# A change to a kernel

A Trainium2 kernel in raw Bass. Each change is traced through the code before it is run; then its result is given, and at the end why.

## The inputs

From the reference program:

~~~python
kernel_name = 'mk_conv_seq_d4_conv_nhwc256_c668d7'
~~~

The reference program's inputs, by name, type and shape:

~~~text
x: float32 [2, 64, 64, 256]
L0_conv_ln1_w: float32 [256]
L0_conv_ln1_b: float32 [256]
L0_conv_qkv_w: float32 [768, 256]
L0_conv_qkv_b: float32 [768]
L0_conv_proj_w: float32 [256, 256]
L0_conv_proj_b: float32 [256]
L0_conv_ln2_w: float32 [256]
L0_conv_ln2_b: float32 [256]
L0_conv_fc1_w: float32 [1024, 256]
L0_conv_fc1_b: float32 [1024]
L0_conv_fc2_w: float32 [256, 1024]
L0_conv_fc2_b: float32 [256]
L1_conv_w1: float32 [2, 8, 32, 32]
L1_conv_b1: float32 [2, 8, 32]
L1_conv_w2: float32 [2, 8, 32, 32]
L1_conv_b2: float32 [2, 8, 32]
L2_conv_qkv_w: float32 [256, 768]
L2_conv_qkv_b: float32 [768]
L2_conv_proj_w: float32 [256, 256]
L2_conv_proj_b: float32 [256]
L2_conv_n1_w: float32 [256]
L2_conv_n1_b: float32 [256]
L2_conv_n2_w: float32 [256]
L2_conv_n2_b: float32 [256]
L2_conv_mlp_w1: float32 [256, 512]
L2_conv_mlp_b1: float32 [512]
L2_conv_mlp_w2: float32 [512, 256]
L2_conv_mlp_b2: float32 [256]
L3_conv_gn_scale: float32 [256]
L3_conv_gn_bias: float32 [256]
L3_conv_w_qkv: float32 [256, 768]
L3_conv_w_out: float32 [256, 256]
L3_conv_b_out: float32 [256]
~~~

## The kernel

This version passes the check below. Parts that the changes do not touch are left out, as marked.

~~~python
import math
from contextlib import ExitStack
import numpy as np
import concourse.bass as bass
from concourse import mybir
F32 = mybir.dt.float32
F16 = mybir.dt.float16
BF16 = mybir.dt.bfloat16
ALU = mybir.AluOpType
ACT = mybir.ActivationFunctionType
AX = mybir.AxisListType
P = 128
B, H, W, C = 2, 64, 64, 256
T = B * H * W
GT = 512
# ... lines 16 to 18 left out
PR, PC = 8, 16
LN_EPS = 1e-5
OPERAND_SCALE = 16.0
PROB_SCALE = 1024.0
FREE = 1
class Phase:
# ... lines 25 to 32 left out
        for sem in self.used:
# ... lines 34 to 36 left out
    def sb(self, name, shape, dt=F32):
        return self.stack.enter_context(self.nc.sbuf_tensor(f"{self.name}_{name}", shape, dt))
    def ps(self, name, shape, dt=F32):
        return self.stack.enter_context(self.nc.psum_tensor(f"{self.name}_{name}", shape, dt))
    def sem(self, name):
        self.used.append(self.stack.enter_context(self.nc.semaphore(f"{self.name}_{name}")))
        return self.used[-1]
    def sems(self, name, n):
        return [self.sem(f"{name}{k}") for k in range(n)]
# ... lines 46 to 50 left out
class Chain:
    def __init__(self, eng, sem, start=0):
        self.eng, self.sem, self.start, self.n = eng, sem, start, 0
    def step(self, ins):
        ins.then_inc(self.sem, 1)
        self.n += 1
    def settle(self):
        self.eng.wait_ge(self.sem, self.start + self.n)
    def link(self, ins):
        self.step(ins)
        self.settle()
def row(ap):
    return ap.rearrange("(o n) -> o n", o=1).broadcast_to([P, ap.shape[0]])
def front_phase(nc, name, kind, x, ident, w_qkv, b_qk, b_v, gamma, beta, qk_out, v_out, heads,
                q_patches, group_affine=None, xn_out=None):
    hd = C // heads
    vw = 2 * hd + 1
    V_UNITS, QK_UNITS = 2, 4
    UNITS = V_UNITS + QK_UNITS
    with Phase(nc, name) as ph:
        idt = ph.sb("ident", [P, P])
# ... lines 72 to 95 left out
        consts = ph.sem("consts")
        bias_ready = ph.sem("bias_ready")
# ... lines 98 to 117 left out
        block = ph.block()
# ... lines 119 to 125 left out
        def _(sp):
# ... lines 127 to 148 left out
            for dst, src in loads:
                sp.dma_start(dst, src).then_inc(weights_in, 16)
# ... lines 151 to 163 left out
        def _(pool):
            pool.sem_inc(qk_lo, FREE)
            pool.memset(eps[:, :], LN_EPS).then_inc(consts, 1)
            for u in range(2):
                v = vs[u][:, :, :].rearrange("p t (h f) -> p (t h) f", f=vw)
                pool.memset(v[:, :, hd:hd + 1], OPERAND_SCALE).then_inc(consts, 1)
            with pool.Fori(0, GROUPS // 2) as i:
                for u in range(2):
                    g = 2 * i + u
                    for m in range(QK_UNITS):
                        pool.wait_ge(qk_hi, QK_UNITS * g + m + 1)
                        pool.tensor_tensor(qks[u][:, m, 1, :], lin[:, m, :], qks[u][:, m, 0, :],
                                           ALU.subtract).then_inc(qk_lo, 1)
        @block.tensor
        def _(pe):
# ... lines 179 to 204 left out
        def _(act):
            act.sem_inc(xt_ready, FREE)
            for u in range(2):
                act.sem_inc(qk_stored[u], FREE)
            act.wait_ge(weights_in, 16 * len(loads))
            act.wait_ge(consts, 3)
            if b_qk is not None:
                act.mul(qkb[:, :], qkb[:, :], OPERAND_SCALE).then_inc(bias_ready, 1)
                act.mul(vb[:, :], vb[:, :], OPERAND_SCALE).then_inc(bias_ready, 1)
                act.wait_ge(bias_ready, 2)
            with act.Fori(0, GROUPS // 2) as i:
                for u in range(2):
                    g = 2 * i + u
                    if kind == "layer":
                        act.wait_ge(var_ready, g + 1)
                        act.activation(std[:, :], mv[:, :, 1], ACT.Sqrt, bias=eps[:, :]).then_inc(std_ready, 1)
                    if kind == "arsinh":
                        steps = Chain(act, act_steps, 2 * g)
# ... lines 223 to 225 left out
                        act.activation(root[:, :, :], root[:, :, :], ACT.Sqrt, bias=1.0).then_inc(root_ready, 1)
# ... lines 227 to 229 left out
                    for c in range(CH):
# ... lines 231 to 233 left out
                        else:
                            ins = act.activation(xT[:, c, :], tp[c][:, :], ACT.Identity,
                                                 bias=bcol[:, c:c + 1], scale=gcol[:, c:c + 1])
# ... lines 237 to 239 left out
                    for m in range(QK_UNITS):
                        act.wait_ge(mm_ready, UNITS * g + V_UNITS + m + 1)
                        bank = mm[V_UNITS + m]
                        bias = qkb[:, m:m + 1] if b_qk is not None else 0.0
# ... lines 244 to 248 left out
                        act.activation(high, src, ACT.Identity, bias=bias, scale=OPERAND_SCALE).then_inc(qk_hi, 1)
        @block.vector
        def _(dve):
            dve.sem_inc(xn_ready, FREE)
            for u in range(2):
                dve.sem_inc(xn_stored[u], FREE)
            for u in range(2):
                dve.sem_inc(v_stored[u], FREE)
            if b_qk is not None:
                dve.wait_ge(bias_ready, 2)
            dve.wait_ge(consts, 3)
            own = {"layer": 2, "arsinh": 1, "group": 1}[kind] + 2 * V_UNITS
            with dve.Fori(0, GROUPS // 2) as i:
                for u in range(2):
                    g = 2 * i + u
                    steps = Chain(dve, dve_steps, own * g)
# ... lines 265 to 267 left out
                    if kind == "layer":
# ... lines 269 to 278 left out
                        for t in range(TPG):
                            last = dve.tensor_scalar(xn[u][:, t, :], x_in[u][:, t, :], mv[:, t, 0:1],
                                                     rstd[:, t:t + 1], ALU.subtract, ALU.mult)
                    if kind == "arsinh":
                        steps.link(dve.scalar_tensor_tensor(aux[:, :, :], x_in[u][:, :, :], -1.0, x_in[u][:, :, :],
                                                            ALU.mult, ALU.max))
                        dve.wait_ge(root_ready, g + 1)
                        dve.tensor_tensor(aux[:, :, :], aux[:, :, :], root[:, :, :], ALU.add).then_inc(sum_ready, 1)
                        dve.wait_ge(log_ready, g + 1)
                        last = dve.tensor_tensor(xn[u][:, :, :], aux[:, :, :], root[:, :, :], ALU.mult)
                    if kind == "group":
                        a = ab[u][:, 0:1, :].broadcast_to([P, TPG, C])
                        b = ab[u][:, 1:2, :].broadcast_to([P, TPG, C])
                        steps.link(dve.tensor_tensor(aux[:, :, :], x_in[u][:, :, :], a, ALU.mult))
                        last = dve.tensor_tensor(xn[u][:, :, :], aux[:, :, :], b, ALU.add)
                    last.then_inc(xn_ready, 1)
                    dve.wait_ge(xn_ready, g + 1 + FREE)
                    dve.sem_inc(x_used[u], 1)
                    dve.wait_ge(v_stored[u], 16 * i + FREE)
                    for k in range(V_UNITS):
                        dve.wait_ge(mm_ready, UNITS * g + k + 1)
                        src = mm[k][:, :].rearrange("p (t c) -> p t c", c=C)
                        dst = vlin[:, k, :].rearrange("p (t c) -> p t c", c=C)
                        if b_qk is not None:
                            bias = vb[:, :].rearrange("p (o c) -> p o c", o=1).broadcast_to([P, 2, C])
                            ins = dve.scalar_tensor_tensor(dst, src, OPERAND_SCALE, bias, ALU.mult, ALU.add)
                        else:
                            ins = dve.tensor_scalar(dst, src, OPERAND_SCALE, None, ALU.mult)
                        steps.link(ins)
                        whole = vlin[:, k, :].rearrange("p (h f) -> p h f", f=hd)
                        parts = vs[u][:, 2 * k:2 * k + 2, :].rearrange("p t (h f) -> p (t h) f", f=vw)
                        steps.link(dve.tensor_copy(parts[:, :, 0:hd], whole))
                        last = dve.tensor_tensor(parts[:, :, hd + 1:vw], whole, parts[:, :, 0:hd], ALU.subtract)
                    last.then_inc(v_split, 1)
                    dve.wait_ge(v_split, g + 1)
                    assert steps.n == own
def global_attention_phase(nc, name, qk, v, ident, out, heads, scale):
    S = H * W
    hd = C // heads
    vw = 2 * hd + 1
    assert 2 * hd == P
    QB = S // GT
    KT = S // P
    QT = GT // P
# ... lines 323 to 335 stand in the diff
    def lows(kt):
        n = sum(by_pool(x) for x in range(kt + 1))
        return kt + 1 - n, n
    D_LOWS, P_LOWS = lows(KT - 1)
    with Phase(nc, name) as ph:
        idf = ph.sb("ident", [P, P])
        id16 = ph.sb("ident16", [P, P], F16)
        q_hl = [ph.sb(f"q_hl{u}", [P, S], F16) for u in range(2)]
        q_hm = [ph.sb(f"q_hm{u}", [P, S], F16) for u in range(2)]
        k_hh = [ph.sb(f"k_hh{u}", [P, S], F16) for u in range(2)]
        k_ll = [ph.sb(f"k_ll{u}", [P, S], F16) for u in range(2)]
        k_lc = [ph.sb(f"k_lc{u}", [P, S], F16) for u in range(2)]
        vt = [ph.sb(f"v{u}", [P, KT, vw], F16) for u in range(2)]
        o_head = [ph.sb(f"o{u}", [P, S // P, hd]) for u in range(2)]
        part_max = ph.sb("part_max", [P, QT, KC])
        neg_max = ph.sb("neg_max", [P, QT])
        max_cols = ph.sb("max_cols", [P, QT, P], F16)
        shift = ph.sb("shift", [P, 1])
        p32 = [ph.sb(f"p32_{k}", [P, GT]) for k in range(4)]
        p_hi = [ph.sb(f"p_hi{k}", [P, GT], F16) for k in range(4)]
        p_lo = [ph.sb(f"p_lo{k}", [P, GT], F16) for k in range(4)]
        o_low = ph.sb("o_low", [P, QT, hd])
        o_sum = ph.sb("o_sum", [P, QT, hd])
        rden = ph.sb("rden", [P, QT])
        st = [ph.ps(f"st{k}", [P, GT]) for k in range(4)]
        mx = [ph.ps(f"mx{k}", [P, 512]) for k in range(2)]
        o_ps = ph.ps("o_ps", [P, 2, 512])
# ... lines 363 to 365 left out
        consts = ph.sem("consts")
        head_loaded = ph.sems("head_loaded", 2)
        st_ready = ph.sem("st_ready")
        exp_done = ph.sem("exp_done")
# ... lines 370 to 379 left out
        head_stored = ph.sems("head_stored", 2)
        block = ph.block()
        LOADS = 8
        @block.sync
        def _(sp):
            def load(n, u):
# ... lines 386 to 394 left out
                for dst, src in parts:
                    sp.dma_start(dst, src).then_inc(head_loaded[u], 16)
# ... lines 397 to 399 left out
            for n in range(HEADS):
# ... lines 401 to 403 left out
                sp.dma_start(out[b * S:(b + 1) * S, h * hd:(h + 1) * hd].rearrange("(t p) f -> p t f", p=P),
                             o_head[u][:, :, :]).then_inc(head_stored[u], 16)
                if n + 2 <= HEADS:
                    load(n + 2, u)
            for u in range(2):
                sp.wait_ge(head_stored[u], 16 * (HEADS // 2) + FREE)
        @block.gpsimd
        def _(pool):
            pool.sem_inc(low_pool, FREE)
            with pool.Fori(0, HEADS // 2) as a:
                for u in range(2):
                    with pool.Fori(0, QB) as qb:
                        j = a * (2 * QB) + u * QB + qb
                        for kt in range(KT):
                            if by_pool(kt):
                                pool.wait_ge(exp_done, j * KT + kt + 5)
                                pool.tensor_tensor(p_lo[kt % 4][:, :], p32[kt % 4][:, :], p_hi[kt % 4][:, :],
                                                   ALU.subtract).then_inc(low_pool, 1)
        @block.tensor
        def _(pe):
# ... lines 424 to 437 left out
            def values(j, kt, u):
                d, p = lows(kt)
                if by_pool(kt):
                    pe.wait_ge(low_pool, j * P_LOWS + p + FREE)
                else:
                    pe.wait_ge(low_dve, j * D_LOWS + d + LOW_START)
                if kt == 0:
                    pe.wait_ge(block_out, j + FREE)
                for tq in range(QT):
                    o = o_ps[:, tq // 2, (tq % 2) * vw:(tq % 2 + 1) * vw]
                    pe.matmul(o, p_hi[kt % 4][:, tq * P:(tq + 1) * P], vt[u][:, kt, :],
                              start=(kt == 0 and tq % 2 == 0), stop=(kt == KT - 1), skip_group_check=True)
                    last = pe.matmul(o[:, 0:hd + 1], p_lo[kt % 4][:, tq * P:(tq + 1) * P], vt[u][:, kt, 0:hd + 1],
                                     start=False, stop=(kt == KT - 1), skip_group_check=True)
                if kt == KT - 1:
                    last.then_inc(block_done, 1)
            def scores(base, kt, u, q0):
                pe.wait_ge(exp_done, base + kt + 1)
                pe.matmul(st[kt % 4][:, :], k_hh[u][:, kt * P:(kt + 1) * P],
                          q_hl[u][:, bass.ds(q0, GT)], start=True, stop=False)
                pe.matmul(st[kt % 4][:, :], k_lc[u][:, kt * P:(kt + 1) * P],
                          q_hm[u][:, bass.ds(q0, GT)], start=False, stop=True).then_inc(st_ready, 1)
# ... lines 460 to 472 left out
            pe.wait_ge(consts, 5)
# ... lines 474 to 487 left out
        def _(act):
            act.sem_inc(exp_done, 4)
            act.wait_ge(consts_in, 16)
            act.activation(id16[:, :], idf[:, :], ACT.Copy).then_inc(consts, 1)
            act.wait_ge(consts, 5)
            with act.Fori(0, HEADS // 2) as a:
                for u in range(2):
                    with act.Fori(0, QB) as qb:
                        j = a * (2 * QB) + u * QB + qb
                        for kt in range(KT):
# ... lines 498 to 504 left out
                            act.activation(p32[kt % 4][:, :], st[kt % 4][:, :], ACT.Exp, bias=shift[:, :],
                                           scale=exp_scale)
                            act.activation(p_hi[kt % 4][:, :], st[kt % 4][:, :], ACT.Exp, bias=shift[:, :],
                                           scale=exp_scale).then_inc(exp_done, 1)
        @block.vector
        def _(dve):
            dve.sem_inc(low_dve, LOW_START)
            for u in range(2):
                dve.sem_inc(head_stored[u], FREE)
            dve.sem_inc(block_out, FREE)
            OWN = 4
# ... lines 516 to 519 left out
            def max_to_cols(mj, steps):
                dve.wait_ge(mx_read, (mj + 1) * UNITS)
                steps.link(dve.tensor_reduce(neg_max[:, :], part_max[:, :, :], AX.X, ALU.max, negate=True))
                steps.link(dve.tensor_scalar(max_cols[:, :, hd], neg_max[:, :], 1.0 / STAT, None, ALU.mult))
                dve.scalar_tensor_tensor(max_cols[:, :, hd + 1], neg_max[:, :], 1.0 / STAT, max_cols[:, :, hd],
                                         ALU.mult, ALU.subtract).then_inc(cols_ready, 1)
            def rows_to_q(mj, u, q0):
                dve.wait_ge(rows_ready, mj + 1)
                dve.tensor_copy(q_hm[u][hd:P, bass.ds(q0, GT)], row_ps[hd:P, :]).then_inc(q_ready, 1)
            def low(j, kt):
                if by_pool(kt):
                    return
                dve.wait_ge(exp_done, j * KT + kt + 5)
                dve.tensor_tensor(p_lo[kt % 4][:, :], p32[kt % 4][:, :], p_hi[kt % 4][:, :],
                                  ALU.subtract).then_inc(low_dve, 1)
            def attend(a, j, u, qb, u_next, q_next):
                steps = Chain(dve, dve_steps, 2 + OWN * j)
# ... lines 537 to 545 left out
                sums = o_ps[:, :, 0:2 * vw].rearrange("p b (t f) -> p b t f", f=vw)
# ... lines 547 to 550 left out
                den = rden[:, :].rearrange("p (t o) -> p t o", o=1).broadcast_to([P, QT, hd])
                dve.wait_ge(head_stored[u], 16 * a + FREE)
                dve.tensor_tensor(o_head[u][:, bass.ds(qb * QT, QT), :], o_sum[:, :, :], den,
                                  ALU.mult).then_inc(block_out, 1)
# ... lines 555 to 557 left out
            dve.memset(max_cols[:, :, :], 0.0).then_inc(consts, 1)
            dve.memset(shift[:, :], math.log(PROB_SCALE)).then_inc(consts, 1)
            dve.wait_ge(zeroed, 2)
            for u in range(2):
                dve.memset(k_lc[u][hd:hd + 2, :], STAT).then_inc(consts, 1)
            dve.wait_ge(consts, 5)
            for k in range(UNITS):
                reduce_unit(0, k)
            max_to_cols(0, Chain(dve, dve_steps, 0))
# ... lines 567 to 572 left out
PATCHES = (H // PR) * (W // PC)
MASKED = -1e30
def window(k):
    wr, wc = PR + k - 1, PC + k - 1
    rows = P // wc
    return wr, wc, rows, -(-wr // rows)
def patch_origin(t, k):
    half = k // 2
    r, c = PR * (t // (W // PC)), PC * (t % (W // PC))
    wr, wc, _, _ = window(k)
    return r, c, min(max(r - half, 0), H - wr), min(max(c - half, 0), W - wc)
def neighbour_masks(k):
    wr, wc, _, _ = window(k)
    out = np.full((3, 3, PR, PC, wr, wc), MASKED, np.float32)
    for vr, tr in enumerate((0, 1, H // PR - 1)):
        for vc, tc in enumerate((0, 1, W // PC - 1)):
            r0, c0, kr0, kc0 = patch_origin(tr * (W // PC) + tc, k)
            for r in range(PR):
                a = min(max(r0 + r - k // 2, 0), H - k) - kr0
                for c in range(PC):
                    b = min(max(c0 + c - k // 2, 0), W - k) - kc0
                    out[vr, vc, r, c, a:a + k, b:b + k] = 0.0
    return (out.reshape(9, P, wr * wc).view(np.uint32) >> 16).astype(np.uint16)
def local_attention_phase(nc, name, qk, v, ident, masks, out, heads, k, scale):
    S = H * W
    hd = C // heads
    vw = 2 * hd + 1
    assert 4 * hd == P
    wr, wc, cr, NC = window(k)
# ... lines 602 to 609 stand in the diff
    with Phase(nc, name) as ph:
        idt = ph.sb("ident", [P, P])
        idb = ph.sb("identb", [P, P], BF16)
        mask = ph.sb("mask", [P, 9, keys], BF16)
        q4 = [ph.sb(f"q{u}", [P, S], F16) for u in range(2)]
# ... lines 615 to 635 stand in the diff
        exp_done = ph.sem("exp_done")
        pt_ready = ph.sem("pt_ready")
# ... lines 638 to 649 stand in the diff
                b, h = n // heads, n % heads
                toks = slice(b * S, (b + 1) * S)
                flat = lambda x: x[:, :, :].rearrange("p r c -> p (r c)")
                for x in range(2):
                    sp.dma_start(q4[u][2 * hd * x:2 * hd * (x + 1), :],
                                 qk[0, h, :, :, toks].rearrange("s d n -> (s d) n")).then_inc(head_loaded[u], 16)
                for x in range(4):
                    sp.dma_start(flat(k4[u])[hd * x:hd * (x + 1), :],
                                 qk[1, h, x // 2, :, toks]).then_inc(head_loaded[u], 16)
            def load_v(b, x):
                img = v[b * S:(b + 1) * S, x * HG * vw:(x + 1) * HG * vw].rearrange("(r c) f -> r c f", c=W)
                for t in range(PATCHES):
                    _, _, r0, c0 = patch_origin(t, k)
                    for ch in range(NC):
# ... lines 664 to 680 stand in the diff
                    load_head(n + 2, u)
                if (n + 1) % HG == 0 and n + 1 + heads - HG < B * heads:
                    load_v(n // heads + 1, n % heads // HG)
            for u in range(2):
                sp.wait_ge(head_stored[u], 16 * (B * heads // 2) + FREE)
        def bodies(eng):
            with eng.Fori(0, B) as b:
# ... lines 688 to 812 stand in the diff
    FT = w1.shape[1] // P if mlp else 0
    with Phase(nc, name) as ph:
        idt = ph.sb("ident", [P, P])
        wp = ph.sb("wp", [P, CH, C])
        bp = ph.sb("bp", [P, C])
        a_in = [ph.sb(f"a{u}", [P, TPG, C]) for u in range(2)]
        x_in = [ph.sb(f"x{u}", [P, TPG, C]) for u in range(2)]
        res = ph.sb("res", [P, TPG, C])
        y = [ph.sb(f"y{u}", [P, TPG, C]) for u in range(2)]
        aT = ph.sb("aT", [P, CH, GT])
        xn = ph.sb("xn", [P, TPG, C])
        aux = ph.sb("aux", [P, TPG, C])
        root = ph.sb("root", [P, TPG, C])
        res2 = ph.sb("res2", [P, TPG, C])
        stats = ph.sb("stats", [P, TPG, 6])
        mv = ph.sb("mv", [P, TPG, 2])
        std = ph.sb("std", [P, TPG])
        rstd = ph.sb("rstd", [P, TPG])
        eps = ph.sb("eps", [P, 1])
        tp = [ph.ps(f"tp{c}", [P, GT]) for c in range(CH)]
        op = [ph.ps(f"op{c}", [P, 512]) for c in range(2)]
        fp = [ph.ps(f"fp{c}", [P, 512]) for c in range(2)]
        if mlp:
            gcol, bcol = ph.sb("gamma", [P, CH]), ph.sb("beta", [P, CH])
            w1s, b1s = ph.sb("w1", [P, CH, FT * P]), ph.sb("b1", [P, FT])
# ... lines 838 to 841 left out
        consts = ph.sem("consts")
        loaded = ph.sems("loaded", 2)
# ... lines 844 to 863 left out
        out_ready = ph.sem("out_ready")
        stored = ph.sems("stored", 2)
        block = ph.block()
# ... lines 867 to 877 left out
        def _(sp):
# ... lines 879 to 886 left out
            def store(g, u):
                sp.wait_ge(out_ready, g + 1 + FREE)
# ... lines 889 to 892 left out
            for dst, src in loads:
                sp.dma_start(dst, src).then_inc(weights_in, 16)
# ... lines 895 to 910 left out
        def _(pool):
            pool.wait_ge(weights_in, 16 * len(loads))
            pool.memset(eps[:, :], LN_EPS).then_inc(consts, 1)
            for i, u, g in groups(pool):
                pool.wait_ge(loaded[u], 16 * (1 + n_x) * (i + 1))
                pool.wait_ge(y_ready, g + FREE)
                pool.tensor_tensor(res[:, :, :], x_in[u][:, :, :],
                                   bp[:, :].rearrange("p (o c) -> p o c", o=1).broadcast_to([P, TPG, C]),
                                   ALU.add).then_inc(res_ready, 1)
                if mlp:
                    pool.wait_ge(y_ready, g + 1 + FREE)
                    pool.wait_ge(out_ready, g + FREE)
                    pool.tensor_tensor(res2[:, :, :], y[u][:, :, :],
                                       b2s[:, :].rearrange("p (o c) -> p o c", o=1).broadcast_to([P, TPG, C]),
                                       ALU.add).then_inc(res2_ready, 1)
        @block.tensor
        def _(pe):
            pe.wait_ge(weights_in, 16 * len(loads))
            def turn(src, done):
                for c in range(CH):
                    for t in range(TPG):
                        last = pe.transpose(tp[c][:, t * P:(t + 1) * P], src[:, t, c * P:(c + 1) * P], idt[:, :])
                    last.then_inc(done, 1)
# ... lines 934 to 941 left out
            for i, u, g in groups(pe):
# ... lines 943 to 946 left out
                pe.wait_ge(out_ready, g + FREE)
# ... lines 948 to 963 left out
        def _(act):
            act.sem_inc(xt_ready if mlp else at_ready, FREE)
            act.wait_ge(weights_in, 16 * len(loads))
            act.wait_ge(consts, 1)
            for i, u, g in groups(act):
                for c in range(CH):
                    act.wait_ge(a_turned, CH * g + c + 1)
                    act.activation(aT[:, c, :], tp[c][:, :], ACT.Copy).then_inc(at_ready, 1)
                if not mlp:
                    continue
                if kind == "layer":
                    act.wait_ge(var_ready, g + 1)
                    act.activation(std[:, :], mv[:, :, 1], ACT.Sqrt, bias=eps[:, :]).then_inc(std_ready, 1)
                else:
                    steps = Chain(act, act_steps, 2 * g)
                    act.wait_ge(y_ready, g + 1 + FREE)
                    steps.link(act.activation(root[:, :, :], y[u][:, :, :], ACT.Square))
                    act.activation(root[:, :, :], root[:, :, :], ACT.Sqrt, bias=1.0).then_inc(root_ready, 1)
# ... lines 982 to 984 left out
                for c in range(CH):
                    act.wait_ge(x_turned, CH * g + c + 1)
                    act.activation(xT[:, c, :], tp[c][:, :], ACT.Identity, bias=bcol[:, c:c + 1],
                                   scale=gcol[:, c:c + 1]).then_inc(xt_ready, 1)
# ... lines 989 to 992 left out
        def _(dve):
# ... lines 994 to 999 left out
            for i, u, g in groups(dve):
                steps = Chain(dve, dve_steps, own * g)
# ... lines 1002 to 1040 left out
def group_stats_phase(nc, name, x, ident, ones_blocks, scale, bias, affine):
    PER = GROUPS // B
    with Phase(nc, name) as ph:
        idt = ph.sb("ident", [P, P])
        ones = ph.sb("ones", [P, P])
        sc = ph.sb("scale", [P, CH])
        bi = ph.sb("bias", [P, CH])
# ... lines 1048 to 1057 left out
        sums = ph.ps("sums", [P, 512])
        consts_in = ph.sem("consts_in")
        consts = ph.sem("consts")
# ... lines 1061 to 1069 left out
        block = ph.block()
        @block.sync
        def _(sp):
            for dst, src in ((idt[:, :], ident), (ones[:, :], ones_blocks), (sc[:, :], scale), (bi[:, :], bias)):
                sp.dma_start(dst, src).then_inc(consts_in, 16)
            for g in range(GROUPS):
                u = g % 2
                if g >= 2:
                    sp.wait_ge(turned, CH * (g - 1))
                sp.dma_start(x_in[u][:, :, :], x[g * GT:(g + 1) * GT].rearrange("(t p) c -> p t c", p=P)).then_inc(loaded[u], 16)
            sp.wait_ge(ab_ready, 1)
            with nc.allow_non_contiguous_dma(reason="512 values a token group"):
                for g in range(GROUPS):
                    for k in range(2):
                        for c in range(CH):
                            sp.dma_start(affine[g, k, c * P:(c + 1) * P].rearrange("(p o) -> p o", o=1),
                                         ab[:, g // PER, c, k:k + 1]).then_inc(stored, 16)
            sp.wait_ge(stored, 16 * 2 * CH * GROUPS)
        @block.gpsimd
        def _(pool):
            pool.memset(eps[:, :], LN_EPS).then_inc(consts, 1)
        @block.tensor
        def _(pe):
            pe.wait_ge(consts_in, 64)
            for g in range(GROUPS):
                u = g % 2
                pe.wait_ge(loaded[u], 16 * (g // 2 + 1))
                if g >= 2:
                    pe.wait_ge(counted, CH * (g - 1))
                for c in range(CH):
                    for t in range(TPG):
                        last = pe.transpose(tp[CH * u + c][:, t * P:(t + 1) * P], x_in[u][:, t, c * P:(c + 1) * P], idt[:, :])
                    last.then_inc(turned, 1)
            n = B * CH
            flat = lambda v: v[:, :, :].rearrange("p b c -> p (b c)")
            for k, src in enumerate((mean, dev)):
                pe.wait_ge(to_sum, k + 1)
                pe.matmul(sums[:, k * n:(k + 1) * n], ones[:, :], flat(src), start=True, stop=True).then_inc(summed, 1)
        @block.scalar
        def _(act):
            act.wait_ge(consts, 1)
            act.wait_ge(to_sum, 3)
            act.activation(var[:, :, :], var[:, :, :], ACT.Sqrt, bias=eps[:, :]).then_inc(std_ready, 1)
        @block.vector
        def _(dve):
            steps = Chain(dve, steps_done)
# ... lines 1116 to 1138 left out
            biases = bi[:, :].rearrange("p (o c) -> p o c", o=1).broadcast_to([P, B, CH])
# ... lines 1140 to 1153 left out
    both = lambda m: np.kron(np.eye(B), m).astype(np.float32)
    ph = 2 * np.pi * np.outer(n, U0 + v) / H
# ... lines 1156 to 1170 left out
def w_transform_phase(nc, name, x, matrix, out, residual=None):
    inverse = residual is not None
    STEPS = H // FEW
    with Phase(nc, name) as ph:
# ... lines 1175 to 1184 left out
        block = ph.block()
# ... lines 1186 to 1192 left out
        def _(sp):
            def load(i, u):
                if inverse:
                    sp.dma_start(x_in[u][:, :, :], packed(x, i, u)).then_inc(loaded[u], 16)
                for b in range(B):
                    dst = (r_in if inverse else x_in)[u][b * W:(b + 1) * W, :, :]
# ... lines 1199 to 1218 left out
        def _(pe):
            pe.wait_ge(m_loaded, 16)
            with pe.Fori(0, STEPS // 2) as i:
                for u in range(2):
                    pe.wait_ge(loaded[u], per * (i + 1))
                    for k in range(2):
                        pe.matmul(pr[2 * u + k][:, :], m[:, :], x_in[u][:, 2 * k:2 * k + 2, :].rearrange("p n c -> p (n c)"),
                                  start=True, stop=True).then_inc(done, 1)
        @block.vector
        def _(dve):
            for u in range(2):
                dve.sem_inc(stored[u], FREE)
            with dve.Fori(0, STEPS // 2) as i:
                for u in range(2):
                    dve.wait_ge(stored[u], 16 * n_out * i + FREE)
                    for k in range(2):
                        part = lambda t: t[u][:, 2 * k:2 * k + 2, :].rearrange("p n c -> p (n c)")
                        dve.wait_ge(done, 2 * (2 * i + u) + k + 1)
                        if inverse:
                            ins = dve.tensor_tensor(part(y), pr[2 * u + k][:, :], part(r_in), ALU.add)
                        else:
                            ins = dve.tensor_copy(part(y), pr[2 * u + k][:, :])
                        ins.then_inc(copied, 1)
def frequency_phase(nc, name, a, ident, fwd_h, inv_h, w_mix, b_mix, g):
# ... lines 1243 to 1249 left out
    with Phase(nc, name) as ph:
        idt = ph.sb("ident", [P, P])
# ... lines 1252 to 1272 left out
        consts = ph.sem("consts")
# ... lines 1274 to 1284 left out
        block = ph.block()
        MIX = 12
        CONSTS = 5
# ... lines 1288 to 1291 left out
        def _(sp):
# ... lines 1293 to 1323 left out
        def _(pe):
# ... lines 1325 to 1361 left out
        def _(act):
# ... lines 1363 to 1369 left out
            for n, j, i in unit_loop(act):
                for m in range(MIX):
                    layer, c, part = m // 6, m % 6 // 2, m % 2
                    act.wait_ge(mixed, n * MIX + m + 1)
                    if layer == 0:
                        act.activation(o1[:, part, c * NM:(c + 1) * NM], mp[m % 2][:, 0:NM], ACT.Relu,
                                       bias=bm[:, 0, part, j:j + 1]).then_inc(mix_read, 1)
# ... lines 1377 to 1415 left out
def build(nc, a, out):
# ... lines 1417 to 1422 left out
    NHL, HDL, NHG, HDG = 8, C // 8, 4, C // 4
# ... lines 1424 to 1492 left out
~~~

## The check

Each version is built for the chip and then run in the instruction-level simulator with its race detector on. The run must end, and the outputs must be finite and agree with the reference within bounds. A version can fail by a data race, a semaphore race, a deadlock, NaN or inf, wrong values, a read of memory that it has not written, or a refusal by the build. The simulator fills memory that was never written with NaN and refuses most reads of bytes that still belong to an earlier tile.

## Change 1, to the kernel above

~~~diff
--- before.py
+++ after.py
@@ -323,13 +323,14 @@
     KC = S // 512
     UNITS = QT * KC
     AHEAD = 3
+    MAX_STEPS = 24
     COL_STEP, ROW_STEP, COPY_STEP = 24, 26, 27
     LOW_START = 3
     HEADS = B * heads
     STAT = 256.0
     exp_scale = scale / OPERAND_SCALE ** 2
     def units_of(kt):
-        upto = lambda x: min(x + -(-x // 4), UNITS)
+        upto = lambda x: min(x * UNITS // MAX_STEPS, UNITS)
         return range(upto(kt), upto(kt + 1))
     def by_pool(kt):
         return kt % 4 == 0
@@ -602,8 +603,11 @@
     keys, ck = wr * wc, cr * wc
     HG = 4
     NHG = heads // HG
-    UN = PATCHES // 2
-    N = 2 * UN
+    N = 2 * PATCHES
+    SB = 4
+    QUADS = N // 4
+    PARTS = 4
+    TWO = 2
     exp_scale = scale / OPERAND_SCALE ** 2
     def rows_of(ch):
         return min(cr, wr - cr * ch)
@@ -615,21 +619,21 @@
         k4 = [ph.sb(f"k{u}", [P, H, W], F16) for u in range(2)]
         vwin = [ph.sb(f"v{x}", [P, PATCHES * NC, HG * vw], F16) for x in range(NHG)]
         o_head = [ph.sb(f"o{u}", [P, PATCHES, hd]) for u in range(2)]
-        neg_max = ph.sb("neg_max", [P, 2, 2])
-        bias = ph.sb("bias", [P, 2, 2])
-        p32 = [ph.sb(f"p{x}", [P, 2, NC * ck]) for x in range(2)]
-        p_hi = [ph.sb(f"ph{x}", [P, 2, NC * P], F16) for x in range(2)]
-        p_lo = [ph.sb(f"pl{x}", [P, 2, NC * P], F16) for x in range(2)]
-        o_low = ph.sb("o_low", [P, 4, hd])
-        o_sum = ph.sb("o_sum", [P, 4, hd])
-        rden = ph.sb("rden", [P, 4])
-        sc = [ph.ps(f"sc{x}", [P, 2, 512]) for x in range(2)]
-        pt = ph.ps("pt", [P, 2, 512])
+        neg_max = ph.sb("neg_max", [P, SB])
+        bias = ph.sb("bias", [P, SB])
+        p32 = [ph.sb(f"p{x}", [P, NC * ck]) for x in range(SB)]
+        p_hi = [ph.sb(f"ph{x}", [P, NC * P], F16) for x in range(SB)]
+        p_lo = [ph.sb(f"pl{x}", [P, NC * P], F16) for x in range(SB)]
+        o_low = [ph.sb(f"o_low{x}", [P, 4, hd]) for x in range(2)]
+        o_sum = [ph.sb(f"o_sum{x}", [P, 4, hd]) for x in range(2)]
+        rden = [ph.sb(f"rden{x}", [P, 4]) for x in range(2)]
+        sc = [ph.ps(f"sc{x}", [P, 512]) for x in range(SB)]
+        pt = [ph.ps(f"pt{x}", [P, 512]) for x in range(2)]
         ov = [ph.ps(f"ov{x}", [P, 512]) for x in range(2)]
         consts_in = ph.sem("consts_in")
         consts = ph.sem("consts")
         head_loaded = ph.sems("head_loaded", 2)
-        v_loaded = ph.sems("v_loaded", NHG)
+        v_loaded = [ph.sems(f"v_loaded{x}_", PARTS) for x in range(NHG)]
         sc_ready = ph.sem("sc_ready")
         max_ready = ph.sem("max_ready")
         bias_ready = ph.sem("bias_ready")
@@ -638,12 +642,13 @@
         hi_ready = ph.sem("hi_ready")
         lo_ready = ph.sem("lo_ready")
         pv_done = ph.sem("pv_done")
-        norm_steps = ph.sem("norm_steps")
+        low_copied = ph.sem("low_copied")
+        sums_read = ph.sem("sums_read")
         out_ready = ph.sem("out_ready")
         head_stored = ph.sems("head_stored", 2)
         block = ph.block()
-        BODIES = B * heads // 2
         PAIRS = HG // 2
+        CONSTS = 1 + SB + NHG
         @block.sync
         def _(sp):
             def load_head(n, u):
@@ -664,17 +669,18 @@
                         n = rows_of(ch)
                         a = r0 + cr * ch
                         sp.dma_start(vwin[x][0:n * wc, t * NC + ch, :],
-                                     img[a:a + n, c0:c0 + wc, :]).then_inc(v_loaded[x], 16)
+                                     img[a:a + n, c0:c0 + wc, :]).then_inc(v_loaded[x][t * PARTS // PATCHES], 16)
+            load_head(0, 0)
             sp.dma_start(idt[:, :], ident).then_inc(consts_in, 16)
             sp.dma_start(mask[:, :, :], masks.rearrange("v p n -> p v n").bitcast(BF16)).then_inc(consts_in, 16)
-            for u in range(2):
-                load_head(u, u)
-            sp.wait_ge(consts, 5)
-            for x in range(NHG):
+            sp.wait_ge(consts, CONSTS)
+            load_v(0, 0)
+            load_head(1, 1)
+            for x in range(1, NHG):
                 load_v(0, x)
             for n in range(B * heads):
                 u = n % 2
-                sp.wait_ge(out_ready, (n + 1) * UN // 2 + FREE)
+                sp.wait_ge(out_ready, (n + 1) * QUADS // 2 + TWO)
                 sp.dma_start(out[n // heads, :, :, n % heads * hd:(n % heads + 1) * hd].rearrange("t p f -> p t f"),
                              o_head[u][:, :, :]).then_inc(head_stored[u], 16)
                 if n + 2 < B * heads:
@@ -688,125 +694,135 @@
                 for x in range(NHG):
                     with eng.Fori(0, PAIRS) as a:
                         yield b * (NHG * PAIRS) + x * PAIRS + a, b, x, a
-        def place(n):
-            return n // UN, n % UN
         @block.tensor
         def _(pe):
             pe.wait_ge(consts_in, 32)
-            pe.wait_ge(consts, 5)
+            pe.wait_ge(consts, CONSTS)
             def scores(pair, n):
-                u, un = place(n)
-                if un == 0:
+                u, t = n // PATCHES, n % PATCHES
+                if t == 0:
                     pe.wait_ge(head_loaded[u], 96 * (pair + 1))
                 pe.wait_ge(exp_done, pair * N + n + 1)
-                for j in range(2):
-                    t = 2 * un + j
-                    r, c, kr, kc = patch_origin(t, k)
-                    vr = 0 if r == 0 else 2 if r == H - PR else 1
-                    vc = 0 if c == 0 else 2 if c == W - PC else 1
-                    dst = sc[n % 2][:, j, 0:keys]
-                    pe.matmul(dst, q4[u][:, t * P:(t + 1) * P], k4[u][:, kr:kr + wr, kc:kc + wc],
-                              start=True, stop=False)
-                    last = pe.matmul(dst, idb[:, :], mask[:, 3 * vr + vc, :], start=False, stop=True)
-                last.then_inc(sc_ready, 1)
+                r, c, kr, kc = patch_origin(t, k)
+                vr = 0 if r == 0 else 2 if r == H - PR else 1
+                vc = 0 if c == 0 else 2 if c == W - PC else 1
+                dst = sc[n % SB][:, 0:keys]
+                pe.matmul(dst, q4[u][:, t * P:(t + 1) * P], k4[u][:, kr:kr + wr, kc:kc + wc],
+                          start=True, stop=False)
+                pe.matmul(dst, idb[:, :], mask[:, 3 * vr + vc, :], start=False, stop=True).then_inc(sc_ready, 1)
             def turn(pair, n):
-                pe.wait_ge(exp_done, pair * N + n + 3)
-                pe.wait_ge(lo_ready, pair * N + n + FREE)
-                for j in range(2):
-                    for ch in range(NC):
-                        last = pe.transpose(pt[0:ck, j, ch * P:(ch + 1) * P], p32[n % 2][:, j, ch * ck:(ch + 1) * ck],
-                                            idt[:, :])
+                pe.wait_ge(exp_done, pair * N + n + 1 + SB)
+                pe.wait_ge(lo_ready, pair * N + n - 1 + TWO)
+                for ch in range(NC):
+                    last = pe.transpose(pt[n % 2][0:ck, ch * P:(ch + 1) * P], p32[n % SB][:, ch * ck:(ch + 1) * ck],
+                                        idt[:, :])
                 last.then_inc(pt_ready, 1)
-            def values(pair, n, x, a):
-                u, un = place(n)
-                pe.wait_ge(lo_ready, pair * N + n + 1 + FREE)
-                quad = n // 2
-                if n % 2 == 0 and quad >= 2:
-                    pe.wait_ge(out_ready, pair * (N // 2) + quad - 1 + FREE)
-                elif n % 2 == 0:
-                    pe.wait_ge(out_ready, pair * (N // 2) + FREE)
-                for j in range(2):
-                    t = 2 * un + j
-                    o = ov[quad % 2][:, (2 * (n % 2) + j) * vw:(2 * (n % 2) + j + 1) * vw]
-                    for ch in range(NC):
-                        vv = vwin[x][0:ck, t * NC + ch, bass.ds(a * (2 * vw) + u * vw, vw)]
-                        first = n % 2 == 0 and j == 0 and ch == 0
-                        pe.matmul(o, p_hi[n % 2][0:ck, j, ch * P:(ch + 1) * P], vv,
-                                  start=first, stop=(ch == NC - 1), skip_group_check=True)
-                        vv = vwin[x][0:ck, t * NC + ch, bass.ds(a * (2 * vw) + u * vw, hd + 1)]
-                        last = pe.matmul(o[:, 0:hd + 1], p_lo[n % 2][0:ck, j, ch * P:(ch + 1) * P], vv,
-                                         start=False, stop=(ch == NC - 1), skip_group_check=True)
-                last.then_inc(pv_done, 1)
+            def values(pair, n, b, x, a):
+                u, t = n // PATCHES, n % PATCHES
+                if t % (PATCHES // PARTS) == 0:
+                    pe.wait_ge(v_loaded[x][t * PARTS // PATCHES], 16 * PATCHES * NC // PARTS * (b + 1))
+                pe.wait_ge(lo_ready, pair * N + n + 1 + TWO)
+                quad = n // 4
+                if n % 4 == 0:
+                    pe.wait_ge(sums_read, pair * QUADS + quad - 1 + TWO)
+                o = ov[quad % 2][:, (n % 4) * vw:(n % 4 + 1) * vw]
+                for ch in range(NC):
+                    vv = vwin[x][0:ck, t * NC + ch, bass.ds(a * (2 * vw) + u * vw, vw)]
+                    first = n % 4 == 0 and ch == 0
+                    pe.matmul(o, p_hi[n % SB][0:ck, ch * P:(ch + 1) * P], vv,
+                              start=first, stop=(ch == NC - 1), skip_group_check=True)
+                    vv = vwin[x][0:ck, t * NC + ch, bass.ds(a * (2 * vw) + u * vw, hd + 1)]
+                    last = pe.matmul(o[:, 0:hd + 1], p_lo[n % SB][0:ck, ch * P:(ch + 1) * P], vv,
+                                     start=False, stop=(ch == NC - 1), skip_group_check=True)
+                if n % 4 == 3:
+                    last.then_inc(pv_done, 1)
             for pair, b, x, a in bodies(pe):
-                pe.wait_ge(v_loaded[x], 16 * PATCHES * NC * (b + 1))
-                for n in range(-2, N + 1):
-                    if 0 <= n < N:
-                        turn(pair, n)
-                    if n + 2 < N:
-                        scores(pair, n + 2)
-                    if n >= 1:
-                        values(pair, n - 1, x, a)
+                for s in range(-3, N + 2):
+                    if s + 3 < N:
+                        scores(pair, s + 3)
+                    if 0 <= s < N:
+                        turn(pair, s)
+                    if s >= 2:
+                        values(pair, s - 2, b, x, a)
         @block.scalar
         def _(act):
-            act.sem_inc(exp_done, 2)
+            act.sem_inc(exp_done, SB)
             act.wait_ge(consts_in, 32)
             act.activation(idb[:, :], idt[:, :], ACT.Copy).then_inc(consts, 1)
             for pair, b, x, a in bodies(act):
-                for n in range(N + 1):
-                    if n < N:
-                        act.wait_ge(bias_ready, pair * N + n + 1)
-                        for j in range(2):
-                            last = act.activation(p32[n % 2][:, j, 0:keys], sc[n % 2][:, j, 0:keys], ACT.Exp,
-                                                  bias=bias[:, n % 2, j:j + 1], scale=exp_scale)
-                        last.then_inc(exp_done, 1)
-                    if n >= 1:
-                        m = n - 1
+                for s in range(N + 5):
+                    if s < N:
+                        act.wait_ge(bias_ready, pair * N + s + 1)
+                        act.activation(p32[s % SB][:, 0:keys], sc[s % SB][:, 0:keys], ACT.Exp,
+                                       bias=bias[:, s % SB:s % SB + 1], scale=exp_scale).then_inc(exp_done, 1)
+                    if 1 <= s <= N:
+                        m = s - 1
                         act.wait_ge(pt_ready, pair * N + m + 1)
-                        act.activation(p_hi[m % 2][0:ck, :, :], pt[0:ck, :, 0:NC * P], ACT.Copy).then_inc(hi_ready, 1)
+                        act.activation(p_hi[m % SB][0:ck, :], pt[m % 2][0:ck, 0:NC * P], ACT.Copy).then_inc(hi_ready, 1)
+                    if s >= 8 and s % 4 == 0:
+                        quad = s // 4 - 2
+                        act.wait_ge(pv_done, pair * QUADS + quad + 1)
+                        sums = ov[quad % 2][:, 0:4 * vw].rearrange("p (t f) -> p t f", f=vw)
+                        act.activation(o_low[quad % 2][:, :, :], sums[:, :, hd + 1:vw], ACT.Copy).then_inc(low_copied, 1)
         @block.vector
         def _(dve):
-            dve.sem_inc(lo_ready, FREE)
-            dve.sem_inc(out_ready, FREE)
-            for u in range(2):
-                dve.sem_inc(head_stored[u], FREE)
-            for x in range(2):
-                dve.memset(p32[x][:, :, :], 0.0).then_inc(consts, 1)
+            dve.sem_inc(lo_ready, TWO)
+            dve.sem_inc(sums_read, TWO)
             for x in range(NHG):
-                dve.memset(vwin[x][:, :, :], 0.0).then_inc(consts, 1)
-            dve.wait_ge(consts, 5)
+                dve.memset(vwin[x][:, NC - 1:PATCHES * NC:NC, :], 0.0).then_inc(consts, 1)
+            for x in range(SB):
+                dve.memset(p32[x][:, :], 0.0).then_inc(consts, 1)
+            dve.wait_ge(consts, CONSTS)
             def maxima(pair, n):
                 dve.wait_ge(sc_ready, pair * N + n + 1)
-                dve.tensor_reduce(neg_max[:, n % 2, :], sc[n % 2][:, :, 0:keys], AX.X, ALU.max,
+                dve.tensor_reduce(neg_max[:, n % SB:n % SB + 1], sc[n % SB][:, 0:keys], AX.X, ALU.max,
                                   negate=True).then_inc(max_ready, 1)
-                dve.wait_ge(max_ready, pair * N + n + 1)
-                dve.tensor_scalar(bias[:, n % 2, :], neg_max[:, n % 2, :], exp_scale, math.log(PROB_SCALE),
-                                  ALU.mult, ALU.add).then_inc(bias_ready, 1)
             def low(pair, n):
                 dve.wait_ge(hi_ready, pair * N + n + 1)
-                dve.tensor_tensor(p_lo[n % 2][0:ck, :, :], pt[0:ck, :, 0:NC * P], p_hi[n % 2][0:ck, :, :],
+                dve.tensor_tensor(p_lo[n % SB][0:ck, :], pt[n % 2][0:ck, 0:NC * P], p_hi[n % SB][0:ck, :],
                                   ALU.subtract).then_inc(lo_ready, 1)
-            def normalise(pair, n):
-                u, un = place(n)
-                quad = n // 2
-                steps = Chain(dve, norm_steps, (pair * (N // 2) + quad) * 3)
-                dve.wait_ge(pv_done, pair * N + n + 1)
-                sums = ov[quad % 2][:, 0:4 * vw].rearrange("p (t f) -> p t f", f=vw)
-                steps.step(dve.tensor_copy(o_low[:, :, :], sums[:, :, hd + 1:vw]))
-                steps.link(dve.reciprocal(rden[:, :], sums[:, :, hd]))
-                steps.link(dve.tensor_tensor(o_sum[:, :, :], sums[:, :, 0:hd], o_low[:, :, :], ALU.add))
-                den = rden[:, :].rearrange("p (t o) -> p t o", o=1).broadcast_to([P, 4, hd])
-                dve.tensor_tensor(o_head[u][:, 2 * un - 2:2 * un + 2, :], o_sum[:, :, :], den,
-                                  ALU.mult).then_inc(out_ready, 1)
+            def add_up(pair, quad):
+                x = quad % 2
+                sums = ov[x][:, 0:4 * vw].rearrange("p (t f) -> p t f", f=vw)
+                dve.wait_ge(out_ready, pair * QUADS + quad - 1 + TWO)
+                dve.wait_ge(low_copied, pair * QUADS + quad + 1)
+                dve.reciprocal(rden[x][:, :], sums[:, :, hd])
+                dve.tensor_tensor(o_sum[x][:, :, :], sums[:, :, 0:hd], o_low[x][:, :, :],
+                                  ALU.add).then_inc(sums_read, 1)
             for pair, b, x, a in bodies(dve):
+                maxima(pair, 0)
+                for s in range(N + 5):
+                    if s + 1 < N:
+                        maxima(pair, s + 1)
+                    if 1 <= s <= N:
+                        low(pair, s - 1)
+                    if s >= 8 and s % 4 == 0:
+                        add_up(pair, s // 4 - 2)
+        @block.gpsimd
+        def _(pool):
+            pool.sem_inc(out_ready, TWO)
+            for u in range(2):
+                pool.sem_inc(head_stored[u], FREE)
+            def biases(pair, n):
+                pool.wait_ge(max_ready, pair * N + n + 1)
+                pool.tensor_scalar(bias[:, n % SB:n % SB + 1], neg_max[:, n % SB:n % SB + 1], exp_scale,
+                                   math.log(PROB_SCALE), ALU.mult, ALU.add).then_inc(bias_ready, 1)
+            def normalise(pair, quad):
+                u, x, t = quad // (QUADS // 2), quad % 2, quad * 4 % PATCHES
+                pool.wait_ge(sums_read, pair * QUADS + quad + 1 + TWO)
+                den = rden[x][:, :].rearrange("p (t o) -> p t o", o=1).broadcast_to([P, 4, hd])
+                pool.tensor_tensor(o_head[u][:, t:t + 4, :], o_sum[x][:, :, :], den,
+                                   ALU.mult).then_inc(out_ready, 1)
+            for pair, b, x, a in bodies(pool):
                 for u in range(2):
-                    dve.wait_ge(head_stored[u], 16 * pair + FREE)
-                for n in range(N + 3):
-                    if n < N:
-                        maxima(pair, n)
-                    if 2 <= n < N + 2:
-                        low(pair, n - 2)
-                    if n >= 4 and n % 2 == 0:
-                        normalise(pair, n - 3)
+                    pool.wait_ge(head_stored[u], 16 * pair + FREE)
+                biases(pair, 0)
+                for s in range(N + 5):
+                    if s + 1 < N:
+                        biases(pair, s + 1)
+                    if s >= 9 and s % 4 == 1:
+                        normalise(pair, s // 4 - 2)
+                normalise(pair, QUADS - 1)
 def tail_phase(nc, name, kind, att, x, ident, w_proj, b_proj, out, patches,
                gamma=None, beta=None, w1=None, b1=None, w2=None, b2=None):
     mlp = kind != "none"
~~~

### Trace

1. Hunks, in the diff's order.
   - Global attention: `MAX_STEPS = 24` and a new `upto`, which reschedules the max units over `kt`.
   - Local attention constants: `N = 2 * PATCHES`, `SB`, `QUADS`, `PARTS`, `TWO`; one patch per step replaces two.
   - Buffers: four each of `p32`, `p_hi`, `p_lo`, `sc`; two each of `pt`, `ov`, `o_low`, `o_sum`, `rden`.
   - Semaphores: `v_loaded` becomes NHG x 4, `norm_steps` goes, and `low_copied` and `sums_read` arrive.
   - SP: load order, a `v_loaded` index by patch, and a new `out_ready` threshold.
   - PE, ACT and DVE loops are rewritten. Pool gains the bias and normalise work.

2. Global units. QT=4 and KC=8 give UNITS=32, with KT=32. The new `upto` gives 0,1,2,4,5,6,8,... and reaches 32 at x=24, so steps 0..23 carry 1,1,2 units repeating and later steps carry none. The old form reached 30 at x=24 and 32 at x=25, so it ended in step 24. Does any unit get lost or arrive after the column step? All 32 are covered once, and they end before `COL_STEP` 24. The old schedule also had steps of two units (steps 0 and 4), so the peak per step against the two `mx` banks is unchanged. The PE loop and the reduce placement are left out. `units_of` stays a partition of 0..31, and `max_to_cols` still waits on `(mj + 1) * UNITS`.

3. Shapes. `assert 4 * hd == P` gives hd=32, so heads=8, vw=65, NHG=2. PATCHES=32, so N=64 and QUADS=16. PSUM: `sc` 4 + `pt` 2 + `ov` 2 = 8 banks, which fits, and each is one 2 KiB bank. `ov` uses 4*65=260 columns. `keys` fitted the same 512 columns before. SBUF growth is about 1 KiB per partition, from the doubled `o_low`, `o_sum` and `rden`.

4. Start-up. `CONSTS = 1 + SB + NHG` = 7: one from ACT (`idb`), two vwin memsets, four p32 memsets. SP issues `load_v` only after `sp.wait_ge(consts, CONSTS)`, so the memsets precede the DMAs. Is any vwin byte now unwritten, since only chunk `NC - 1` is zeroed? `rows_of(ch) = min(cr, wr - cr * ch)`: every chunk but the last has cr rows, so its DMA fills cr*wc = ck partitions. PE reads `0:ck` only. The last chunk is zeroed in full by the slice `NC - 1:PATCHES * NC:NC`, 32 entries. No unwritten read. For p32, `exp` writes 0:keys and the memset covers up to NC*ck.

5. v_loaded. Part t*4//32 = t//8 receives 8 patches x NC DMAs of 16, matching `16 * PATCHES * NC // PARTS * (b + 1)`. Waits occur at t=0,8,16,24 for both u. Can the b=1 loads run under b=0 reads? SP calls `load_v(1, 0)` after head n=3, when out_ready reaches 4*8+2. Pool's increment there follows sums_read, low_copied and pv_done, hence all value matmuls of pairs 0 and 1. The waits on that semaphore are over too, so no mixing of increments arises.

6. sc ring. `scores` waits exp_done >= pair*N+n+1 with a start of 4. n=4 needs one exp, exp 0, the last reader of `sc[0]`; maxima 0 precedes it through max_ready and bias_ready. For n=63, exp 59 is required. `neg_max[n%4]` is rewritten by maxima n after sc_ready n, which follows exp n-4 and so bias n-4. `bias[n%4]` is rewritten after max_ready n, so exp n-4 has read it.

7. pt ring. `turn(n)` waits exp_done n+5, that is exp n, and lo_ready >= n+1 with a start of 2, that is low n-2. For n=2 this is low 0, which follows hi 0; both readers of `pt[0]` are done. ACT reading `pt[1]` while DVE reads `pt[0]` uses two banks. On one bank, low waits hi_ready, so ACT and DVE never overlap there. For pair 1, n=0: the threshold is 65, count 63, low 62, also slot 0. No collision.

8. p32, p_hi, p_lo. Exp s overwrites `p32[s%4]`; ACT has earlier waited pt_ready for turn s-2, past turn s-4. Hi m overwrites `p_hi[m%4]` after turn m. PE order places values(m-3) before turn m, and the Trainium skill's TensorE page states that matmuls start and complete in program order, so values(m-4) is finished. Low n follows hi n, so the same order covers `p_lo`. Across pairs, turn(pair+1, 0) follows values(pair, 63).

9. ov. `values` at n%4==0 waits sums_read >= quad+1 with a start of 2: count quad-1, so quad-2 was added up. Quad 2 needs quad 0. ACT's `o_low` copy precedes `add_up` through low_copied, so ACT and DVE do not read one ov bank together. `start` is set once per bank, at n%4==0, ch=0. Later patches have disjoint columns whose bits are clear, so their first write overwrites and the `p_lo` matmul then adds. This is the idiom the Trainium skill's PSUM page allows. Only n%4==3 increments pv_done, 16 per pair, as ACT counts.

10. Normalisation buffers. ACT rewrites `o_low[x]` for quad q+2 after pv_done of that quad, whose values waited for add_up q. `add_up(q)` waits out_ready count q-1, so normalise q-2 has read `o_sum[x]` and `rden[x]`. Does Pool see `rden`, whose reciprocal has no increment? The next DVE instruction carries `sums_read`; the skill calls VectorE's queue strict FIFO, and the instructions run one behind the other. Closed, as the reciprocal precedes it on one queue into Pool's wait. The pair does not depend on itself: the add does not read `rden`.

11. Pool operands: `bias`, `neg_max`, `o_sum`, `rden`, `o_head` are all SBUF, so no PSUM touch. DVE's `low` and `add_up` take one PSUM input each. Pool normalises at s=9,13,...,65 (quads 0..14), and quad 15 after the loop: 16 per pair. Targets `t = quad * 4 % 32`, `u = quad // 8`, are right. The store threshold `(n + 1) * 8 + 2` matches.

12. Deadlock by hand. Early trip: PE s=-3..-1 issues scores 0..2; DVE max 0, Pool bias 0, ACT exp 0; PE s=0 scores(3), turn(0). Middle, s=16: ACT does exp 16, hi 15, then waits pv_done for quad 2, values(11), a PE step-13 item already ahead of turn 15. DVE add_up(2) waits normalise 0, Pool step 9, which needs max 10 and sums_read 3, both earlier. PE values(16) at step 18 waits add_up(2), DVE step 16. Last: ACT s=68 waits quad 15, values(63), PE step 65, needing low 63 at DVE step 64 and hi 63 at ACT step 64. DVE s=68 adds quad 15; Pool finishes. Every wait points to earlier work.

13. head_stored. Pool seeds FREE before its loop and waits `16 * pair + FREE`; SP stores depend on out_ready alone. Next-pair waits therefore resolve, and the final 16*8+1 is met. `load_head(n + 2, u)` follows head n's completion, so q4/k4 readers are done.

14. Weighing. No fault was found. The riskiest new access is Pool's read of `rden` and `o_sum` beside DVE's next add_up, closed by `dve.wait_ge(out_ready, pair * QUADS + quad - 1 + TWO)`. The small remaining risks are the left-out global lines and the stepped slice in the vwin memset. The forecast is a pass.

Verdict before the run: it passes the check (chance of passing: 85 in 100).

### Result

The version passed the check.

## Why change 1 passed

A near version failed with a data race:

~~~text
PsumBankConflict: PSUM bank conflict (core 0): DVE READ(l0_ov0) and the earlier Activation READ(l0_ov0) both use PSUM bank 6, partitions 0-31, and nothing orders them: the earlier instruction is Activation instruction #197 and engine DVE is only synchronized with Activation instructions through #196.
Prior Instruction I-5960 : ACT Activation wait:S[l0_pv_done]>=R[Activation_tmp_5957] out=[dt.float32@l0_o_low0_set:[[128, 128], [1, 128]]] in=[dt.float32@l0_ov0_set+33:[[512, 128], [65, 4], [1, 32]], 0, 1, 0] func=ActivationFunctionType.Copy  update:S[l0_low_copied]++1
[cut]
~~~

From that version to this one:

~~~diff
--- before.py
+++ after.py
@@ -324,4 +324,5 @@
     UNITS = QT * KC
     AHEAD = 3
+    MAX_STEPS = 24
     COL_STEP, ROW_STEP, COPY_STEP = 24, 26, 27
     LOW_START = 3
@@ -330,5 +331,5 @@
     exp_scale = scale / OPERAND_SCALE ** 2
     def units_of(kt):
-        upto = lambda x: min(x + -(-x // 4), UNITS)
+        upto = lambda x: min(x * UNITS // MAX_STEPS, UNITS)
         return range(upto(kt), upto(kt + 1))
     def by_pool(kt):
@@ -643,5 +644,4 @@
         pv_done = ph.sem("pv_done")
         low_copied = ph.sem("low_copied")
-        inverted = ph.sem("inverted")
         sums_read = ph.sem("sums_read")
         out_ready = ph.sem("out_ready")
@@ -785,8 +785,7 @@
                 x = quad % 2
                 sums = ov[x][:, 0:4 * vw].rearrange("p (t f) -> p t f", f=vw)
-                dve.wait_ge(pv_done, pair * QUADS + quad + 1)
                 dve.wait_ge(out_ready, pair * QUADS + quad - 1 + TWO)
-                dve.reciprocal(rden[x][:, :], sums[:, :, hd]).then_inc(inverted, 1)
                 dve.wait_ge(low_copied, pair * QUADS + quad + 1)
+                dve.reciprocal(rden[x][:, :], sums[:, :, hd])
                 dve.tensor_tensor(o_sum[x][:, :, :], sums[:, :, 0:hd], o_low[x][:, :, :],
                                   ALU.add).then_inc(sums_read, 1)
@@ -811,5 +810,4 @@
             def normalise(pair, quad):
                 u, x, t = quad // (QUADS // 2), quad % 2, quad * 4 % PATCHES
-                pool.wait_ge(inverted, pair * QUADS + quad + 1)
                 pool.wait_ge(sums_read, pair * QUADS + quad + 1 + TWO)
                 den = rden[x][:, :].rearrange("p (t o) -> p t o", o=1).broadcast_to([P, 4, hd])
~~~

The easiest place to break is the drain of an `ov` bank. Two engines read it: ACT copies the low halves into `o_low`, and DVE's `reciprocal` and add read the denominators and high halves. Both follow the quad's `pv_done`, so that semaphore orders them after PE but not against each other.

In `add_up`, `dve.wait_ge(low_copied, pair * QUADS + quad + 1)` stands before `reciprocal`, so both DVE reads start after ACT's copy has completed. In the near version `reciprocal` came after the `pv_done` and `out_ready` waits, before `low_copied`. The message shows this: DVE READ and Activation READ of `l0_ov0` on bank 6, with ACT's copy carrying `update:S[l0_low_copied]++1`. The DVE half is cut, but `reciprocal` is the only DVE read of `ov` that the near version places ahead of the `low_copied` wait. The columns differ (`sums[:, :, hd]` against `hd + 1:vw`), which does not help: the deciding rule, from the message and the Trainium skill's PSUM page, is per bank and quadrant and covers read against read. The `out_ready` wait covers an older quad only.

Before the change, DVE alone drained `ov`.

The PE refill is held by `sums_read`, raised by the add, which stands behind `reciprocal` on DVE's queue.

The trace in hindsight. The forecast was right. Step 9 decided it: it says ACT's `o_low` copy precedes `add_up` through `low_copied`, so the two engines do not read one `ov` bank together. That is the near version's fault exactly, although step 14 ranked Pool's read of `rden` and `o_sum` as riskier.

The pass settles, for the simulator, the doubts about the stepped `vwin` memset and the missing increment on `reciprocal`; step 10 infers the latter from queue order, and no chip was run. Step 2 rested partly on left-out lines of the global phase, as it said.

To carry over. When the drain of a PSUM bank is split between ACT and DVE, check that a semaphore from one engine's read comes before every read by the other, not just the last, even where the columns are disjoint.
